# A change to a kernel

A Trainium2 kernel in Tile. Each change is traced through the code before it is run; then its result is given, and at the end why.

## The inputs

From the reference program:

~~~python
kernel_name = 'mk_sandwich_d1_jaxref_r4_75e187'
~~~

The reference program's inputs, by name, type and shape:

~~~text
L0_attn_hidden_states: float32 [8, 512, 1024]
L0_attn_Wq: float32 [1024, 1024]
L0_attn_Wk: float32 [1024, 1024]
L0_attn_Wv: float32 [1024, 1024]
L0_attn_Wo: float32 [1024, 1024]
L0_ffn_weight: float32 [1024, 1024]
L0_ffn_bias: float32 [1024]
L0_ffn_lora_A: float32 [3, 16, 1024]
L0_ffn_lora_B: float32 [3, 1024, 16]
L0_ffn_lora_start_indices: int32 [4]
~~~

## The kernel

This version passes the check below. Parts that the changes do not touch are left out, as marked.

~~~python
from collections import defaultdict
from contextlib import ExitStack
import concourse.bass as bass
import concourse.tile as tile
from concourse import mybir
from concourse.bass import ts
from concourse.masks import make_identity
from concourse._compat import with_exitstack
F32 = mybir.dt.float32
I32 = mybir.dt.int32
AF = mybir.ActivationFunctionType
ALU = mybir.AluOpType
PSUM = bass.MemoryType.PSUM
DRAM = bass.MemoryType.DRAM
P = 128
B, S, E = 8, 512, 1024
HEADS, HD = 16, 64
NT = S // P
NK = E // P
NH = NK // 2
HT = S // 2
NG = 2
HALF = 512
NLORA, RANK = 3, 16
NR = NLORA * RANK
EPS = 1e-5
MASK_VAL = -1e9
ALL = slice(None)
PRODUCTS = [
    ("L11", "R11", "a"),
    ("S2", "T2", "b"),
    ("S1", "T1", "c"),
    ("S3", "T3", "b"),
    ("L12", "R21", "a"),
    ("L22", "T4", "d"),
    ("S4", "R22", "c"),
]
NP = len(PRODUCTS)
GROUPS = {
    "P1": ("L11", "R11", "A"),
    "P2": ("L12", "R21", "c11"),
    "P3": ("S4", "R22", "A"),
    "P4": ("L22", "T4", "c21"),
    "P5": ("S1", "T1", "c22"),
    "P6": ("S2", "T2", "U"),
    "P7": ("S3", "T3", "c12"),
}
ORDER = ["P1", "P2", "P4", "P5", "P7", "P6", "P3"]
LAST = ["P1", "P6", "P5", "P7", "P2", "P4", "P3"]
SUB = 256
SUBS = {
    "P1": ("L11", "R11", "a"),
    "P2": ("L12", "R21", "a"),
    "P3": ("S4", "R22", "c"),
    "P4": ("L22", "T4", "d"),
    "P5": ("S1", "T1", "c"),
    "P6": ("S2", "T2", "b"),
    "P7": ("S3", "T3", "b"),
}
SLOTS = ["P6", "P1", "P3", "P5", "P4", "P7", "P2"]
QK = {"P1": "A", "P2": "B", "P6": "D", "P7": "E", "P4": "F", "P5": "D", "P3": "E"}
ACCS = {"a": 1, "b": 2, "c": 2, "d": 1}
SLOT_L = {"L11": 0, "L12": 1, "S3": 2, "L22": 3, "S1": 4, "S2": 5, "S4": 6}
SLOT_R = {"R11": 0, "R21": 1, "T3": 2, "R22": 3, "T1": 4, "T2": 5, "T4": 6}
SUM_R = ((4, 2, 0), (5, 3, 4), (6, 1, 5), (2, 3, 2))
SUM_L = ((4, 2, 3, ALU.add), (5, 4, 0, ALU.subtract), (2, 0, 2, ALU.subtract), (6, 1, 5, ALU.subtract))
LORA = {
    "P2": (0, (0, 1, 6)), "P3": (0, (2, 3, 7)), "P7": (1, (2, 3, 7)), "P4": (1, (4, 5, 8)),
}
LORA_SUB = {"P2": (0, 0), "P3": (0, 1), "P7": (1, 1), "P4": (1, 2)}
class Product:
    def __init__(self, nc, pool, tmp, shape, name, mm, dest):
        self.nc, self.pool, self.tmp, self.shape, self.name = nc, pool, tmp, shape, name
        self.mm, self.dest = mm, dest
        self.acc, self.t = {}, {}
    def product(self, n):
        a = PRODUCTS[n][2]
        first = a not in self.acc
        if first:
            self.acc[a] = self.pool.tile(self.shape, F32, tag="acc", name=f"acc{a}_{self.name}")
        self.mm(self.acc[a], n, first)
    def _tmp(self, n):
        self.t[n] = self.tmp.tile(self.shape, F32, tag=n, name=f"{n}_{self.name}")
        return self.t[n]
# ... lines 85 to 116 left out
):
    nc = tc.nc
    ctx.enter_context(tc.manual_schedule())
    const = ctx.enter_context(tc.tile_pool(name="const", bufs=1))
    dram = ctx.enter_context(tc.tile_pool(name="dram", bufs=1, space=DRAM))
    ident = const.tile([P, P], F32, name="ident")
    make_identity(nc, ident)
    eps = const.tile([P, 1], F32, name="eps")
    nc.gpsimd.memset(eps, EPS)
    eps_sd = const.tile([P, 1], F32, name="eps_sd")
    attn = [dram.tile([P, NG, 2, 7, 2, P], F32, name=f"attn_{b}") for b in range(B)]
    x1d = [dram.tile([P, NT, E], F32, name=f"x1_{b}") for b in range(B)]
    x1t = [dram.tile([P, NT, NK, P], F32, name=f"x1t_{b}") for b in range(B)]
    htd = [dram.tile([P, S], F32, name=f"ht_{b}") for b in range(B)]
    vd = [dram.tile([P, NT, E], F32, name=f"vd_{b}") for b in range(B)]
    xop = [dram.tile([P, 49, 2, 2, P], F32, name=f"xop_{n}") for n in range(B // 2)]
    wqk_d = [dram.tile([P, 49, 2, 2, P], F32, name=f"wqk_{g}") for g in range(NG)]
    w2_d = {n: dram.tile([P, 8, 49, 64], F32, name=f"{n}_d") for n in ("wo", "wf")}
    events = defaultdict(list)
    def run(tick, filler):
# ... lines 137 to 144 left out
        for e in evs:
            if not isinstance(e, tuple):
                e()
            elif e[0] == "post":
                e[1](next(got))
    def at(tick, fn, kind=None):
        events[tick].append((kind, fn) if kind else fn)
    def run_rest():
        for k in sorted(events):
            run(k, None)
        assert not events, sorted(events)
    N2 = len(GROUPS) * NP
    env = {}
    LW = {"wv": {}, "wo": {}, "wf": {}}
    RX = {}
    C = {}
    hts = {}
    role = {n: i for i, n in enumerate(("R11", "R21", "R12", "R22", "T1", "T2", "T4"))}
    def load_left(pool, src, n, tag):
        i, j = int(n[1]) - 1, int(n[2]) - 1
        t = LW["wv"]["S3" if n == "L21" else n] = pool.tile([P, 7, 2, SUB], F32, tag=tag, name=f"wv_{n}")
        nc.sync.dma_start(out=t[:, 0:4], in_=src[i, j])
    def sub_left(n, step, eng):
        t = LW["wv"][n]
        out, x, y, op = SUM_L[step]
        eng.tensor_tensor(t[:, out], t[:, x], t[:, y], op=op)
    def sum_left(pool, n, part, eng):
        W = LW["wv"]
        x, y, op = {
            "S1": ("S3", "L22", ALU.add), "S3": ("L11", "S3", ALU.subtract),
            "S2": ("S1", "L11", ALU.subtract), "S4": ("L12", "S2", ALU.subtract),
        }[n]
        c = slice(2 * part, min(2 * part + 2, 7))
        if n not in W:
            W[n] = pool.tile([P, 7, 2, SUB], F32, tag=n, name=f"wv_{n}")
        eng.tensor_tensor(W[n][:, c], W[x][:, c], W[y][:, c], op=op)
    def load_sums(pool, name, n, tag):
        t = LW[name][n] = pool.tile([P, 8, 7, 64], F32, tag=tag, name=f"{name}_{n}")
        nc.sync.dma_start(out=t, in_=w2_d[name][:, :, 7 * SLOT_L[n] : 7 * SLOT_L[n] + 7])
    def open_right(pool, q, n):
        RX[q, n] = pool.tile([P, 7, 2, P], F32, tag=f"g{role[n]}", name=f"{n}_{q}")
    def load_right(pool, q, n):
        g, h = int(n[1]) - 1, int(n[2]) - 1
        open_right(pool, q, n)
        if q < B:
            nc.sync.dma_start(out=RX[q, n], in_=attn[q][:, g, h])
            return
        src = x1t[q - B]
        nc.sync.dma_start(
            out=RX[q, n][:, 0:4].rearrange("p (t k) c n -> p t (k c n)", t=2),
            in_=src[:, 2 * h : 2 * h + 2, ts(g, NH), :].rearrange("p t k n -> p t (k n)"),
        )
    def sub_right(q, n, eng):
        t = RX[q, n]
        for out, x, y in SUM_R:
            eng.tensor_tensor(t[:, out], t[:, x], t[:, y], op=ALU.subtract)
    def sum_right(pool, q, n, eng, part=slice(0, 3)):
        x, y = {"T1": ("R12", "R11"), "T2": ("R22", "T1"), "T4": ("R21", "T2"), "T3": ("R22", "R12")}[n]
        if (q, n) in RX:
            pass
        elif n == "T3":
            RX[q, n] = RX[q, "R12"]
        else:
            open_right(pool, q, n)
        for c in (slice(0, 2), slice(2, 4), slice(4, 7))[part]:
            eng.tensor_tensor(RX[q, n][:, c], RX[q, x][:, c], RX[q, y][:, c], op=ALU.subtract)
    def next_roles():
        old = dict(role)
        for new, was in (("R11", "R11"), ("R21", "R21"), ("R12", "T4"), ("R22", "T1"),
                         ("T1", "R12"), ("T2", "T2"), ("T4", "R22")):
            role[new] = old[was]
    def open_c(q, tag):
        C[q, tag] = env["cp"].tile(
            [P, 2, HALF], F32, tag=tag, bufs=env["cbufs"] if tag[0] == "c" else 1, name=f"{tag}_{q}"
        )
    class Group:
        def __init__(self, q, g):
            self.q, self.name = q, f"{q}_{g}"
            self.L, self.R, self.tag = GROUPS[g]
            self.W = LW["wv" if q < 0 else "wo" if q < B else "wf"]
            self.lora = LORA.get(g) if q >= B else None
            self.acc, self.t, self.opened = {}, {}, False
        def product(self, p):
            l, r, a = SUBS[p]
            first = a not in self.acc
            if first:
                self.acc[a] = env["acc"].tile(
# ... lines 232 to 252 left out
        def dest(self, i, j):
            if not self.opened:
                self.opened = True
                open_c(self.q, self.tag)
            return C[self.q, self.tag][:, j, ts(i, SUB)]
        def drain(self, p):
            acc, t = self.acc, self.t
            add = lambda out, x, a: nc.vector.tensor_tensor(out, acc[a], x, op=ALU.add)
            if p == "P1":
                for n, k in (("p1", 1), ("u2", 2)):
                    t[n] = env["tmp"].tile([P, SUB], F32, tag=n, bufs=k, name=f"{n}_{self.name}")
# ... lines 264 to 271 left out
            elif p == "P3":
                add(self.dest(0, 1), t["u2"], "c")
    def combine(q, out, x, y, eng):
        for j in (ALL,) if eng is nc.vector else (0, 1):
            eng.tensor_tensor(C[q, out][:, j], C[q, x][:, j], C[q, y][:, j], op=ALU.add)
    COMBINE = (
        (18, nc.vector, "c11", "c11", "A"), (38, nc.gpsimd, "c21", "c21", "c12"),
        (45, nc.vector, "U", "U", "A"), (46, nc.vector, "c22", "c22", "U"),
        (47, nc.gpsimd, "c21", "c21", "U"), (48, nc.vector, "c12", "c12", "c22"),
        (52, nc.vector, "c22", "c22", "A"),
    )
    def products(q0, count, order):
        cur, before, todo = None, None, None
        def fill(q, g, p):
            nonlocal cur, before, todo
            if p == 0:
                before = cur
                cur = Group(q, order(q)[g]) if q < q0 + count else None
            name = SLOTS[p]
            group = before if name == "P3" else cur
            if group:
                group.product(name)
            if todo:
                todo[0].drain(todo[1])
            todo = (group, name) if group else None
        for n in range(count * N2 + 4):
            q, m = divmod(n, N2)
            g, p = divmod(m, NP)
            run(n, lambda q=q, g=g, p=p: fill(q0 + q, g, p))
    ln = {}
    def stats(key, srcs, step):
        small = env["small"]
        if step == 0:
            ln[key] = small.tile([P, 2, 6], F32, tag="bnst", name=f"bn_{key}")
        if step < 2:
            nc.vector.bn_stats(ln[key][:, step, :], srcs[step])
        if step == 1:
            mv = small.tile([P, 2], F32, tag="mv", name=f"mv_{key}")
            nc.vector.bn_aggr(mv, ln[key])
            ln[key] = mv
        if step == 2:
            mv = ln[key]
            sd = small.tile([P, 1], F32, tag="sd", name=f"sd_{key}")
            nc.scalar.activation(sd, mv[:, 1:2], AF.Sqrt, bias=eps, scale=1.0)
            ln[key] = mv, sd
        if step == 3:
            mv, sd = ln[key]
            rs = small.tile([P, 1], F32, tag="rstd", name=f"rstd_{key}")
            nc.vector.reciprocal(rs, sd)
            nb = small.tile([P, 1], F32, tag="nb", name=f"nb_{key}")
            nc.vector.tensor_scalar(nb, mv[:, 0:1], rs, -1.0, op0=ALU.mult, op1=ALU.mult)
            ln[key] = rs, nb
    def norm(key, dst, src):
        rs, nb = ln[key]
        nc.scalar.activation(dst, src, AF.Identity, bias=nb, scale=rs)
    stay, operands, early, psum = ExitStack(), ExitStack(), ExitStack(), ExitStack()
    right = lambda to, name, bufs=1: to.enter_context(
        tc.tile_pool(name=name, bufs=bufs, side="right")
# ... lines 330 to 334 left out
    ps_p = env["acc"] = psum.enter_context(tc.tile_pool(name="ps_p0", bufs=1, space=PSUM))
    ps_t = psum.enter_context(tc.tile_pool(name="ps_t0", bufs=2, space=PSUM))
    xp = early.enter_context(tc.tile_pool(name="xp", bufs=4))
    chp = early.enter_context(tc.tile_pool(name="ch0", bufs=2))
    xs = {}
    dve, pool = nc.vector, nc.gpsimd
    def load_x(b, t):
        xs[b, t] = xp.tile([P, E], F32, tag="x", name=f"x_{b}_{t}")
        nc.sync.dma_start(out=xs[b, t], in_=x[b, ts(t, P), :])
    def stats_x(b, t, step):
        stats(f"v{b}_{t}", [xs[b, t][:, ts(h, HALF)] for h in range(2)], step)
    def norm_x(b, t):
        for h in range(2):
            v = xs[b, t][:, ts(h, HALF)]
            norm(f"v{b}_{t}", v, v)
    def transpose_x(b, t, g):
        pt = ps_t.tile([P, NH, P], F32, tag="tp", name=f"ptx_{b}_{t}_{g}")
        for k in range(NH):
            nc.tensor.transpose(pt[:, k, :], xs[b, t][:, ts(NH * g + k, P)], ident)
        return pt
    def keep_x(b, t, g, pt):
        h, c = divmod(t, 2)
        n = f"R{g + 1}{h + 1}"
        if c == 0:
            open_right(gvp, b - B, n)
        nc.scalar.copy(
            RX[b - B, n][:, 2 * c : 2 * c + 2], pt[:, :, :].rearrange("p (k c) n -> p k c n", k=2)
        )
    def store_operand(b, n):
        m = SLOT_R[n]
        nc.sync.dma_start(out=xop[b // 2][:, 7 * m : 7 * m + 7, b % 2], in_=RX[b - B, n])
    def store_v(b, tag, half, h):
        nc.sync.dma_start(out=vd[b][:, 2 * h : 2 * h + 2, ts(half, HALF)], in_=C[b - B, tag])
    def plan_x(b, base):
# ... lines 369 to 375 left out
        for n, k in (("R11", 11), ("R21", 18), ("R12", 25), ("R22", 32)):
            g, h = int(n[1]) - 1, int(n[2]) - 1
            for c in range(2):
                t = 2 * h + c
                at(base + k + c, lambda t=t, g=g: transpose_x(b, t, g), "pe")
                at(base + k + c, lambda pt, t=t, g=g: keep_x(b, t, g, pt), "post")
            at(base + k + 3, lambda n=n: sub_right(b - B, n, pool))
        for n, k in (("T1", 38), ("T2", 45), ("T4", 52), ("T3", 63)):
            eng = dve if n in ("T1", "T3") else pool
            for m in range(3):
                at(
                    base + k + (m if eng is dve else 0),
                    lambda n=n, m=m, eng=eng: sum_right(gvp, b - B, n, eng, slice(m, m + 1)),
                )
        for n, k in (
            ("R11", 18), ("R21", 25), ("R22", 40), ("T1", 44), ("T2", 54), ("T4", 60), ("T3", 69)
        ):
            at(base + k, lambda n=n: store_operand(b, n))
    def prepare(t):
        for m in range(4):
            stats_x(0, t, m)
        norm_x(0, t)
    tags = {"L11": "L11", "L12": "L12", "L22": "L22", "L21": "S3"}
    nc.scalar.activation(eps_sd, eps, AF.Sqrt)
    for n in (0, 1, "L11", 2, 3, "L12", "L22", "L21"):
        if isinstance(n, int):
            load_x(0, n)
        else:
            load_left(wvp if n == "L21" else wvl, wv, n, tags[n])
    for t in range(2):
        prepare(t)
    for g in range(2):
        for t in range(2):
            keep_x(0, t, g, transpose_x(0, t, g))
    for k in range(4):
        sub_left("L11", k, dve)
    sub_right(-B, "R11", dve)
    at(0, lambda: sub_right(-B, "R21", dve))
    for t in (2, 3):
        at(t - 2, lambda t=t: prepare(t))
    for k in range(4):
        at(2 + k // 2, lambda k=k: sub_left("L12", k, dve))
    for g in range(2):
        for t in (2, 3):
            at(3 + 2 * g + t - 2, lambda t=t, g=g: transpose_x(0, t, g), "pe")
            at(3 + 2 * g + t - 2, lambda pt, t=t, g=g: keep_x(0, t, g, pt), "post")
    for k, n in ((5, "R12"), (7, "R22")):
        at(k, lambda n=n: sub_right(-B, n, dve))
    for k, n in ((6, "T1"), (8, "T2"), (9, "T4"), (21, "T3")):
        for m in range(3):
            at(k + m // 2, lambda n=n, m=m: sum_right(gvp, -B, n, dve, slice(m, m + 1)))
    for k, n in ((11, "L22"), (13, "S3")):
        for m in range(4):
            at(k + m // 2, lambda n=n, m=m: sub_left(n, m, dve))
    for k, n, eng in ((16, "S1", dve), (24, "S3", dve), (29, "S2", dve), (34, "S4", pool)):
        for m in range(4):
            at(k + m, lambda n=n, m=m, eng=eng: sum_left(wvp, n, m, eng))
    for n, k in (("R11", 1), ("R21", 4), ("R22", 9), ("T1", 12), ("T2", 13), ("T4", 16), ("T3", 30)):
        at(k, lambda n=n: store_operand(0, n))
    for b in range(B):
        base = b * N2
        if b + 1 < B:
            plan_x(b + 1, base)
        for k, *op in COMBINE:
            at(base + k, lambda b=b, op=op: combine(b - B, *op[1:], op[0]))
        for k, tag, half, h in ((22, "c11", 0, 0), (53, "c21", 1, 0), (54, "c12", 1, 1), (57, "c22", 0, 1)):
            at(base + k, lambda b=b, tag=tag, half=half, h=h: store_v(b, tag, half, h))
    def plan_sums(pool, name, src, dst, ticks):
        cell = {}
        def load():
            t = cell["t"] = (pool["ch"] if pool is work2 else pool).tile([P, 7, 7, 64], F32, tag="chunk", name=f"wc_{name}")
            nc.sync.dma_start(out=t[:, 0:4, 0:4], in_=src)
        def sums(m):
            t = cell["t"]
            out, x, y, op = SUM_L[m % 4]
            if m < 4:
                out, x, y = (t[:, i, 0:4] for i in (out, x, y))
            else:
                out, x, y = (t[:, :, i] for i in (out, x, y))
            nc.gpsimd.tensor_tensor(out, x, y, op=op)
        def store():
            nc.sync.dma_start(out=dst, in_=cell["t"][:, :, :, :].rearrange("p r s n -> p (r s) n"))
        first, step, last = ticks
        at(first, load)
        for m in range(8):
            at(first + (4 if pool is chp else 3) + int(m * step), lambda m=m: sums(m))
        at(last, store)
    def plan_part(pool, name, n, ticks):
        if name in NG_NAMES:
            g, (k, w, half) = NG_NAMES[name], (n // 4, n // 2 % 2, n % 2)
            src, dst = wqk[g, k, w, half], wqk_d[g][:, :, k, w, ts(half, 64)]
        else:
            k, c = divmod(n, 4)
            src = {"wo": wo, "wf": wf}[name][k, c]
            dst = w2_d[name][:, n]
        plan_sums(pool, f"{name}_{n}", src, dst, ticks)
    NG_NAMES = {"g0": 0, "g1": 1}
    for n, b in enumerate((1, 2, 3, 3, 4, 5, 6, 7)):
        base = b * N2 + (22 if n == 3 else 0)
        plan_part(chp, "g0", n, (base, 1, base + 12))
    at((B - 1) * N2 + 34, lambda: start_ring())
    UQ = NG * B // 2
    PAIRS = B
    phase_a, streams, work2 = ExitStack(), ExitStack(), {}
    def start_ring():
        early.close()
        work2["ring"] = streams.enter_context(tc.tile_pool(name="ring", bufs=9))
        for n in range(8):
            load_slot(n)
    slots = {}
    def load_slot(n):
        if n >= UQ * N2:
            return
        u, m = divmod(n, N2)
        g, bp = divmod(u, B // 2)
        l, r, _ = GROUPS[list(QK)[m // NP]]
        sl, sr, _ = PRODUCTS[m % NP]
        slots[n] = []
        for tag, src, i in (
            ("ls", wqk_d[g], 7 * SLOT_L[l] + SLOT_L[sl]), ("xs", xop[bp], 7 * SLOT_R[r] + SLOT_R[sr])
        ):
            t = work2["ring"].tile([P, 2, 2, P], F32, tag=tag, name=f"{tag}_{n}")
            nc.sync.dma_start(out=t, in_=src[:, i])
            slots[n].append(t)
    CU = {}
    def open_cu(u, tag):
        CU[u, tag] = cq.tile([P, 2, 2, 2, 2, P], F32, tag=tag, name=f"{tag}_q{u}")
    def quad_group(u, m):
        n0 = u * N2 + m * NP
        def mm(acc, p, first):
            ls, xs_ = slots.pop(n0 + p)
            for w in range(2):
                for k in range(2):
                    nc.tensor.matmul(
                        acc[:, :, w, :], lhsT=ls[:, k, w, :], rhs=xs_[:, :, k, :],
                        start=(first and w == 0 and k == 0), stop=True, skip_group_check=True,
                    )
        name = list(QK)[m]
        opened = []
        def dest(i, j):
            if not opened:
                opened.append(1)
                open_cu(u, QK[name])
            return CU[u, QK[name]][:, i, j]
        return Product(nc, ps_p, pw, [P, 2, 2, P], f"q{u}_{name}", mm, dest)
    def add_cu(u, out, x, i, eng):
        o, x = CU[u, out][:, i], CU[u, x][:, i]
        eng.tensor_tensor(o, o, x, op=ALU.add)
    qk = {}
    m = {}
    def rotate(u, j, q, step, eng=None):
        e, o = (CU[u, n][:, q] for n in (("B", "F"), ("E", "D"))[j])
        ev, ov = (v.rearrange("p j s w n -> p j (s w) n") for v in (e, o))
        tab = [
            v[:, j * HT : (j + 1) * HT].rearrange("p (j n) -> p j n", j=2).unsqueeze(2)
            .broadcast_to([P, 2, 4, P]) for v in (cos, sin)
        ]
        if step in (0, 2):
            i, v = step // 2, (ov, ev)[step // 2]
            m[i, q] = pw.tile([P, 2, 4, P], F32, tag=f"m{i}", bufs=2 - i, name=f"m{i}_{u}_{j}_{q}")
            nc.vector.tensor_tensor(m[i, q], v, tab[1], op=ALU.mult)
        elif step in (1, 3):
            v = (ov, ev)[step // 2]
            nc.vector.tensor_tensor(v, v, tab[0], op=ALU.mult)
        elif step == 4:
            eng.tensor_tensor(ev, ev, m[0, q], op=ALU.add)
            eng.tensor_tensor(ov, ov, m[1, q], op=ALU.add)
        else:
            for h in range(4):
                i = 2 * q + h // 2
                if (u, i) not in qk:
                    qk[u, i] = work2["qk"].tile([P, NT, 2, 2, P], F32, tag="qk", name=f"qk_{u}_{i}")
                for c, v in ((0, e), (1, o)):
                    r = (h % 2) * HD + c * 32
                    nc.sync.dma_start(
                        out=qk[u, i][r : r + 32, 2 * j : 2 * j + 2], in_=v[h * 32 : (h + 1) * 32]
                    )
    def plan_unit(u, base):
        dve, pool = nc.vector, nc.gpsimd
        end = u + 1 == UQ
        for k, eng, out, x in (
            (15, pool, "B", "A"), (22, pool, "A", "D"), (29, pool, "E", "A"), (36, pool, "F", "E"),
        ):
            for i in range(2):
                at(base + k, lambda out=out, x=x, i=i, eng=eng: add_cu(u, out, x, i, eng))
        for k, i, out, x in (
            (43, 0, "A", "D"), (44, 0, "D", "E"), (44, 1, "A", "D"), (45, 1, "D", "E"),
            (49 if end else 50, 0, "E", "A"), (51, 1, "E", "A"),
        ):
            at(base + k, lambda out=out, x=x, i=i: add_cu(u, out, x, i, dve))
        for j, q, ticks in (
            (0, 0, (38, 39, 40, 41, 42, 44)),
            (0, 1, (41, 42, 45, 46, 47, 49) if end else (46, 47, 48, 49, 50, 52)),
            (1, 0, (46, 47, 49, 49, 49, 49) if end else
                   (48, 49, 51, 51, 51, 52) if u == 0 else (52, 53, 54, 55, 56, 58)),
            (1, 1, (52, 53, 54, 55, 56, 58) if end else (57, 58, 59, 60, 61, 63)),
        ):
            eng = dve if (end or u == 0) and j and not q else pool
            for step in range(6):
                at(base + ticks[step], lambda j=j, q=q, s=step, e=eng: rotate(u, j, q, s, e))
    ops = {}
    class Pair:
        def __init__(self, u, n):
            self.u = u
            self.i, self.s = divmod(n, 2)
            self.g, bp = divmod(u, B // 2)
            self.b = 2 * bp + self.s
            self.name = f"{u}_{n}"
            self.pr, self.sm, self.ps = {}, {}, {}
        def load(self):
            self.v = work2["v"].tile([P, NT, P], F32, tag="v", name=f"v_{self.name}")
            nc.sync.dma_start(out=self.v, in_=vd[self.b][:, :, ts(NH * self.g + self.i, P)])
        def scores(self, qbs):
            qT, kT = (qk[self.u, self.i][:, :, self.s, w] for w in range(2))
            if self.u + 1 == UQ and qbs[0] == 3:
                ps = [
                    ps_p.tile([P, S], F32, tag="acc", name=f"s_{self.name}_{qbs[0]}_{j}") for j in range(2)
                ]
            else:
                ps = ps_s.tile([P, 2, S], F32, tag="s", name=f"s_{self.name}_{qbs[0]}")
                ps = [ps[:, j, :] for j in range(2)]
            at = 0
            for qb in qbs:
                L = (qb + 1) * P
                for j in range(2):
                    r = slice(j * HD, (j + 1) * HD)
                    nc.tensor.matmul(
                        ps[j][:, at : at + L],
                        lhsT=qT[r, qb],
                        rhs=kT[r, : qb + 1],
# ... lines 606 to 610 left out
        def exps(self, qbs):
            pr = work2["work"].tile([P, 2, S], F32, tag="pr", bufs=4, name=f"pr_{self.name}_{qbs[0]}")
            at = 0
            for qb in qbs:
                L = (qb + 1) * P
                v = self.pr[qb] = pr[:, :, at : at + L]
                at += L
                nm = work2["small"].tile([P, 2], F32, tag="nm", name=f"nm_{self.name}_{qb}")
                sm = self.sm[qb] = work2["small"].tile([P, 2], F32, tag="sm", name=f"sm_{self.name}_{qb}")
                for j in range(2):
                    nc.vector.tensor_tensor_reduce(
# ... lines 622 to 626 left out
                        op0=ALU.add,
                        op1=ALU.min,
                        accum_out=nm[:, j : j + 1],
                    )
# ... lines 631 to 634 left out
        def scale(self, qbs):
            for qb in qbs:
                rs = work2["small"].tile([P, 2], F32, tag="rs", name=f"rs_{self.name}_{qb}")
                nc.vector.reciprocal(rs, self.sm[qb])
                for j in range(2):
                    v = self.pr[qb][:, j, :]
                    nc.scalar.mul(v, v, rs[:, j : j + 1])
        def transpose(self, qbs):
            if qbs[0] == 0:
                self.pT = [
                    work2["work"].tile([P, NT, S], F32, tag="pT", name=f"pT_{self.name}_{j}")
                    for j in range(2)
                ]
            self.pt = []
            for j in range(2):
                pt = ps_t.tile([P, NT, P], F32, tag="tp", name=f"ptp_{self.name}_{qbs[0]}_{j}")
                n = 0
                for qb in qbs:
                    for kb in range(qb + 1):
                        nc.tensor.transpose(pt[:, n, :], self.pr[qb][:, j, ts(kb, P)], ident)
                        n += 1
                self.pt.append(pt)
        def keep(self, qbs):
            for j in range(2):
                act = j == 0 and (self.u + 1 < UQ or qbs[0] != 2)
                copy = nc.scalar.copy if act else nc.vector.tensor_copy
                if qbs[0] == 0:
                    copy(self.pT[j][:, 0, 0 : 2 * P], self.pt[j][:, 0:2, :])
                    copy(self.pT[j][:, 1, P : 2 * P], self.pt[j][:, 2, :])
                else:
                    (qb,) = qbs
                    copy(self.pT[j][:, : qb + 1, ts(qb, P)], self.pt[j][:, : qb + 1, :])
        def values(self):
            self.po = po = ps_v.tile([P, S], F32, tag="v", name=f"po_{self.name}")
            for kb in range(NT):
                for j in range(2):
                    nc.tensor.matmul(
                        po[j * HD : (j + 1) * HD, kb * P :],
                        lhsT=self.v[:, kb, ts(j, HD)],
                        rhs=self.pT[j][:, kb, kb * P :],
                        start=(kb == 0),
                        stop=(kb == NT - 1),
                    )
        def store(self):
            key = self.b, self.g
            if key not in ops:
                ops[key] = work2["ops"].tile(
                    [P, 2, 4, 2, P], F32, tag="ops", bufs=2, name=f"ops_{self.b}_{self.g}"
                )
            kq, i = divmod(self.i, 2)
            nc.vector.tensor_copy(
                ops[key][:, :, kq : kq + 3 : 2, i, :],
                self.po[:, :].rearrange("p (h t n) -> p h t n", h=2, t=2),
            )
        def sum(self, step):
            t, name = ops[self.b, self.g], f"opt_{self.b}_{self.g}"
            if step == 0:
                self.t = work2["ops"].tile([P, 2, 3, 2, P], F32, tag="opt", bufs=1, name=name)
            part = lambda i: t[:, :, i] if i < 4 else self.t[:, :, i - 4]
            if step < 4:
                out, x, y = SUM_R[step]
                nc.gpsimd.tensor_tensor(part(out), part(x), part(y), op=ALU.subtract)
            else:
                nc.sync.dma_start(out=attn[self.b][:, self.g, :, 0:4], in_=t)
                nc.sync.dma_start(out=attn[self.b][:, self.g, :, 4:7], in_=self.t)
        def plan(self, base, last=12, alone=False):
            A, B2, C3 = (0, 1), (2,), (3,)
            at(base - 4, self.load)
            for k, qbs in ((0, A), (2, B2), (4, C3)):
                at(base + k - alone, lambda qbs=qbs: self.scores(qbs), "pe")
                at(base + k - alone, lambda _, qbs=qbs: self.exps(qbs), "post")
            for k, qbs in ((6, A), (8, B2), (10, C3)):
                at(base + k - (4 if alone else 2), lambda qbs=qbs: self.scale(qbs))
                at(base + k, lambda qbs=qbs: self.transpose(qbs), "pe")
                at(base + k, lambda _, qbs=qbs: self.keep(qbs), "post")
            at(base + last, self.values, "pe")
            at(base + last, lambda _: self.store(), "post")
            if self.i == NH - 1:
                for m, k in enumerate((14, 15, 16, 17, 19)):
                    at(base + k, lambda m=m: self.sum(m))
    products(-B, B, lambda q: ORDER)
    psum.close()
    operands.close()
    late = {k - (B * N2 + 4): events[k] for k in sorted(events)}
    events.clear()
    events.update(late)
    cq, pw, trig = (
        streams.enter_context(tc.tile_pool(name=name, bufs=1)) for name in ("cq", "pw", "trig")
    )
    ps_p = phase_a.enter_context(tc.tile_pool(name="ps_p", bufs=3, space=PSUM))
    ps_s = phase_a.enter_context(tc.tile_pool(name="ps_s", bufs=1, space=PSUM))
    ps_t = phase_a.enter_context(tc.tile_pool(name="ps_t", bufs=2, space=PSUM))
    ps_v = phase_a.enter_context(tc.tile_pool(name="ps_v", bufs=1, space=PSUM))
    cos = trig.tile([P, S], F32, name="cos")
    sin = trig.tile([P, S], F32, name="sin")
    idx_sb = const.tile([P, B + 2], F32, name="idx_sb")
    sel = const.tile([P, B], F32, name="sel")
    def start_attention():
        stay.close()
        for name, bufs in (("small", 4), ("ops", 2), ("qk", 5), ("v", 3), ("work", 2), ("ac", 1), ("ch", 1)):
            work2[name] = right(phase_a, name, bufs)
        ac = work2["ac"]
        mask = work2["mask"] = ac.tile([P, S], F32, name="mask")
        nc.sync.dma_start(out=cos, in_=rope[0])
        nc.sync.dma_start(out=sin, in_=rope[1])
        nc.gpsimd.memset(mask, 0.0)
        nc.gpsimd.affine_select(
            out=mask[:, S - P :], in_=mask[:, S - P :], compare_op=ALU.is_ge, fill=MASK_VAL,
            base=0, pattern=[[-1, P]], channel_multiplier=1,
        )
        select_adapters(ac)
    def select_adapters(ac):
        nc.sync.dma_start(out=idx_sb, in_=lora_idx)
        st_i = ac.tile([P, 4], I32, name="st_i")
        nc.sync.dma_start(out=st_i, in_=starts.to_broadcast([P, 4]))
        st_f = ac.tile([P, 4], F32, name="st_f")
        nc.vector.tensor_copy(st_f, st_i)
        le = ac.tile([P, 4, B], F32, name="le")
        for n in range(4):
            nc.vector.tensor_scalar(
                le[:, n, :], idx_sb[:, 2:], st_f[:, n : n + 1], None, op0=ALU.is_ge
            )
        low = ac.tile([P, B], F32, name="low")
        nc.vector.tensor_scalar(low, le[:, 0, :], -1.0, 2.0, op0=ALU.mult, op1=ALU.add)
        nc.vector.tensor_tensor(low, low, le[:, 1, :], op=ALU.mult)
        nc.vector.tensor_tensor(low, low, le[:, 0, :], op=ALU.add)
        nc.vector.tensor_scalar(sel, le[:, 3, :], 3.0, None, op0=ALU.add)
        nc.vector.tensor_tensor(sel, sel, low, op=ALU.subtract)
        nc.vector.tensor_tensor(sel, sel, le[:, 2, :], op=ALU.mult)
        nc.vector.tensor_tensor(sel, sel, low, op=ALU.add)
        nc.vector.tensor_scalar(sel, sel, idx_sb[:, 0:1], None, op0=ALU.is_equal)
    at(10, start_attention)
    todo = [(w, n) for w in ("g1", "wo", "wf") for n in range(8)]
    for u in range(UQ + 1):
        for k in (16,) if u == 0 else (9, 19, 29) if u < UQ else (20, 32):
            base = u * N2 + k
            plan_part(work2, *todo.pop(0), (base, 0.5, base + 7))
    assert not todo
    cur, before = None, None
    def unit_product(n):
        nonlocal cur, before
        u, m = divmod(n, N2)
        m, p = divmod(m, NP)
        if p == 0:
            before, cur = cur, quad_group(u, m)
        cur.product(p)
        if p:
            cur.drain(p)
        elif before:
            before.drain(NP)
        load_slot(n + 8)
    for u in range(UQ + 1):
        base = u * N2
        if u < UQ:
            plan_unit(u, base)
        if 0 < u < UQ - 1:
            for n in range(PAIRS):
                Pair(u - 1, n).plan(base + 10 + (n * N2 + PAIRS // 2) // PAIRS)
        elif u == UQ - 1:
            for n in range(PAIRS):
                Pair(u - 1, n).plan(base + 9 + 5 * n, last=11)
            for n in range(PAIRS):
                Pair(u, n).plan(base + 51 + 6 * n, alone=True)
        if u < UQ:
            for n in range(base, base + N2):
                run(n, lambda n=n: unit_product(n))
        else:
            run(base, lambda: cur.drain(NP))
            for k in range(base + 1, base + 10):
                run(k, None)
            streams.close()
            wop = tc.alloc_tile_pool(name="w2", bufs=1)
            gp = tc.alloc_tile_pool(name="g2", bufs=1)
            for k, n in ((14, "R11"), (16, "R12"), (18, "R22"), (20, "R21")):
                at(base + k, lambda n=n: load_right(gp, 0, n))
            for k, n in ((24, "L11"), (30, "L12"), (36, "L22"), (42, "S1")):
                at(base + k, lambda n=n: load_sums(wop, "wo", n, n))
            for k, n in ((26, "T1"), (30, "T2"), (34, "T4"), (38, "T3")):
                for m in range(3):
                    at(base + k + m, lambda n=n, m=m: sum_right(gp, 0, n, nc.gpsimd, slice(m, m + 1)))
            run_rest()
    phase_a.close()
    with ExitStack() as a:
        wop2 = a.enter_context(tc.tile_pool(name="w2b", bufs=1, side="right"))
        cp = a.enter_context(tc.tile_pool(name="cp", bufs=1, side="right"))
        lc = a.enter_context(tc.tile_pool(name="lc", bufs=1, side="right"))
        rows = a.enter_context(tc.tile_pool(name="rows", bufs=3, side="right"))
        small = a.enter_context(tc.tile_pool(name="small2", bufs=3, side="right"))
        tmp = a.enter_context(tc.tile_pool(name="tmp2", bufs=1, side="right"))
        ps_p = a.enter_context(tc.tile_pool(name="ps_p2", bufs=1, space=PSUM))
        ps_t = a.enter_context(tc.tile_pool(name="ps_t2", bufs=2, space=PSUM))
        env.update(acc=ps_p, cp=cp, tmp=tmp, small=small, cbufs=2)
        la_sb = lc.tile([P, NK, HD], F32, name="la_sb")
        nc.gpsimd.memset(la_sb, 0.0)
        nc.sync.dma_start(out=la_sb[:, :, 0:NR], in_=lora_a.rearrange("(k p) r -> p k r", p=P))
        lb_sb = lc.tile([P, E], F32, name="lb_sb")
        nc.gpsimd.memset(lb_sb, 0.0)
        env["lb"] = lb_sb
        nc.sync.dma_start(out=lb_sb[0:NR, :], in_=lora_b)
        nc.sync.dma_start(out=lb_sb[HD : HD + NR, :], in_=lora_b)
        nc.sync.dma_start(out=lb_sb[NR : NR + 1, :], in_=bias)
        NQ = 2 * B
        hto = {}
        def load_ht(b):
            t = hts[b] = lc.tile([P, 9, P], F32, tag="htb", name=f"htb_{b}")
            nc.sync.dma_start(out=t[:, 0:4], in_=htd[b][:, :].rearrange("p (t n) -> p t n", t=NT))
        def sub_ht(b):
            t = hts[b]
            nc.gpsimd.tensor_tensor(t[:, 4:6], t[:, 0:2], t[:, 2:4], op=ALU.subtract)
            nc.gpsimd.tensor_tensor(t[:, 6:9], t[:, 0:6:2], t[:, 1:6:2], op=ALU.subtract)
        def halves(q, t):
            h, j = divmod(t, 2)
            tags = (("c11", "c21"), ("c12", "c22") if q + 1 == NQ else ("c22", "c12"))[h]
            return [C[q, tag][:, j, :] for tag in tags]
        row = {}
        def load_row(q, t):
            row[q, t] = rows.tile([P, E], F32, tag="row", name=f"row_{q}_{t}")
            src = x[q, ts(t, P), :] if q < B else x1d[q - B][:, t, :]
            nc.sync.dma_start(out=row[q, t], in_=src)
        def add_row(q, t, h):
            c = halves(q, t)[h]
            nc.gpsimd.tensor_tensor(c, c, row[q, t][:, ts(h, HALF)], op=ALU.add)
        def store_rows(q, t):
            for h, c in enumerate(halves(q, t)):
                dst = x1d[q][:, t, ts(h, HALF)] if q < B else out[q - B, ts(t, P), ts(h, HALF)]
                nc.sync.dma_start(out=dst, in_=c)
        xT = {}
        def transpose_x1(q, t, g):
            if (q, t // 2) not in xT:
                xT[q, t // 2] = cp.tile([P, 2, NK, P], F32, tag="xT", name=f"xT_{q}_{t // 2}")
            pt = ps_t.tile([P, NH, P], F32, tag="tp", name=f"ptf_{q}_{t}_{g}")
            for k in range(NH):
                nc.tensor.transpose(pt[:, k, :], row[q, t][:, ts(NH * g + k, P)], ident)
            return pt
        def keep_x1(q, t, g, pt):
            nc.scalar.copy(xT[q, t // 2][:, t % 2, ts(g, NH), :], pt)
        def lora_in(q, h):
            ph = ps_t.tile([P, NH, P], F32, tag="tp", name=f"ph_{q}_{h}")
            for k in range(NK):
                r = (k % 2) * HD
                nc.tensor.matmul(
                    ph[r : r + HD, 0:2, :], lhsT=la_sb[:, k, :], rhs=xT[q, h][:, :, k, :],
                    start=(k < 2), stop=(k >= NK - 2),
                )
            return ph
        def lora_keep(q, h, ph):
            ht = hto[q, h] = lc.tile([P, 2 * P], F32, tag="ht", name=f"ht_{q}_{h}")
            nc.vector.tensor_scalar(
                ht, ph[:, 0:2, :], sel[:, q : q + 1], idx_sb[:, 1:2], op0=ALU.mult, op1=ALU.add
            )
        def store_x1(q, h):
            nc.sync.dma_start(out=htd[q][:, h * 2 * P : (h + 1) * 2 * P], in_=hto[q, h])
            nc.sync.dma_start(out=x1t[q][:, 2 * h : 2 * h + 2], in_=xT[q, h])
        def plan_right(q, base):
            at(base + 6, next_roles)
            for n, k in (("R11", 10), ("R21", 17), ("R12", 24), ("R22", 31)):
                at(base + k, lambda n=n: load_right(gp, q, n))
                if q >= B:
                    at(base + k + 4, lambda n=n: sub_right(q, n, nc.gpsimd))
            for n, k in (("T1", 38), ("T2", 45), ("T4", 52), ("T3", 63)):
                eng = nc.vector if q >= B and n in ("T1", "T3") else nc.gpsimd
                for m in range(3):
                    at(
                        base + k + (m if eng is nc.vector else 0),
                        lambda n=n, m=m, eng=eng: sum_right(gp, q, n, eng, slice(m, m + 1)),
                    )
        def plan_left(base):
            for n, k in zip(("L11", "L12", "L22", "S1", "S3", "S2", "S4"), (10, 22, 34, 46, 56, 64, 72)):
                pool = wop2 if n in ("S3", "S2", "S4") else wop
                at(base + k, lambda n=n, pool=pool: load_sums(pool, "wf", n, n))
        def plan_rows(q, base):
            for t in range(NT):
# ... lines 907 to 915 left out
                if q < B:
# ... lines 917 to 923 left out
                    for g in range(2):
                        at(k + 20 + g, lambda t=t, g=g: transpose_x1(q, t, g), "pe")
                        at(k + 20 + g, lambda pt, t=t, g=g: keep_x1(q, t, g, pt), "post")
                    if t % 2:
                        at(k + 23, lambda t=t: lora_in(q, t // 2), "pe")
                        at(k + 23, lambda ph, t=t: lora_keep(q, t // 2, ph), "post")
                        at(k + 26, lambda t=t: store_x1(q, t // 2))
        def plan_last(q, base):
            def ready(t, h):
                key = f"y{q}_{t}"
                if key not in ln:
                    ln[key] = small.tile([P, 2, 6], F32, tag="bnst", name=f"bn_{key}")
                nc.vector.bn_stats(ln[key][:, h, :], halves(q, t)[h])
            def moments_of(t):
                key = f"y{q}_{t}"
                mv = small.tile([P, 2], F32, tag="mv", name=f"mv_{key}")
                nc.vector.bn_aggr(mv, ln[key])
                sd = small.tile([P, 1], F32, tag="sd", name=f"sd_{key}")
                nc.scalar.activation(sd, mv[:, 1:2], AF.Sqrt, bias=eps, scale=1.0)
                ln[key] = mv, sd
            def end(t, h, eng):
                key = f"y{q}_{t}"
                c = halves(q, t)[h]
                norm(key, c, c)
                eng.tensor_tensor(c, c, row[q, t][:, ts(h, HALF)], op=ALU.add)
                nc.sync.dma_start(out=out[q - B, ts(t, P), ts(h, HALF)], in_=c)
            def sum_c12(j):
                nc.vector.tensor_tensor(
                    C[q, "c12"][:, j, :], C[q, "A"][:, j, :], C[q, "U"][:, j, :], op=ALU.add
                )
            dve, pool = nc.vector, nc.gpsimd
            for t in range(3):
                at(base + 34, lambda t=t: load_row(q, t))
            for t in range(2):
                at(base + 46 + t, lambda t=t: [ready(t, 0), ready(t, 1), moments_of(t)])
                at(base + 47 + t, lambda t=t: [stats(f"y{q}_{t}", None, 3), end(t, 0, pool), end(t, 1, pool)])
            at(base + 48, lambda: [load_row(q, 3), ready(2, 1)])
            at(base + 49, lambda: [sum_c12(0), ready(2, 0), moments_of(2), ready(3, 1)])
            at(base + 52, lambda: [sum_c12(1), ready(3, 0), moments_of(3), stats(f"y{q}_2", None, 3),
                                   stats(f"y{q}_3", None, 3)])
            at(base + 53, lambda: [end(2, 0, pool), end(2, 1, dve), end(3, 0, pool), end(3, 1, dve)])
        load_sums(wop2, "wo", "S3", "S3")
        for n, k in (("S2", 3), ("S4", 9)):
            at(k, lambda n=n: load_sums(wop2, "wo", n, n))
        for q in range(NQ):
            base = q * N2
            if q + 1 < NQ:
                plan_right(q + 1, base)
# ... lines 972 to 975 left out
            if q == B - 1:
                plan_left(base)
            dve, pool = nc.vector, nc.gpsimd
            for k, e, res, l, r in (
                (18, dve, "c11", "c11", "A"), (38, pool, "c21", "c21", "c12"), (45, dve, "U", "U", "A"),
                (46, dve, "c22", "c22", "U"), (47, pool, "c21", "c21", "U"),
                (48, dve, "c12", "c12", "c22"), (52, dve, "c22", "c22", "A"),
            ) if q + 1 < NQ else (
                (18, dve, "U", "U", "A"), (31, dve, "c12", "c12", "U"), (33, dve, "U", "U", "c22"),
                (34, pool, "c22", "c22", "c12"), (39, pool, "c11", "c11", "A"),
                (45, dve, "c21", "c21", "c12"),
            ):
                at(base + k, lambda a=(q, res, l, r, e): combine(*a))
# ... lines 989 to 996 left out
_OUTS = [((B, S, E), "float32")]
def _shape_constants():
# ... lines 999 to 1003 left out
    rope = np.stack([np.tile(np.cos(ang).T, (4, 1)), np.tile(np.sin(ang).T, (4, 1))])
# ... lines 1005 to 1022 left out
):
# ... lines 1024 to 1026 left out
    def by_octets(w):
        w = np.asarray(w).reshape(2, 2, 2, P, NG, 2, 4, HD // 2, 2)
        w = w.transpose(4, 2, 3, 8, 0, 5, 1, 6, 7).reshape(NG, 2, P, 4, 4, 2, 64)
        return w.transpose(0, 1, 5, 2, 3, 4, 6)
    def by_quarters(w):
        w = np.asarray(w).reshape(2, 2, 2, P, 2, 2, SUB)
        return w.transpose(4, 0, 3, 5, 1, 2, 6).reshape(2, 2, P, 4, 2, SUB)
    def by_parts(w):
        w = w.reshape(2, 2, P, 4, 2, 4, 64).transpose(4, 5, 2, 0, 1, 3, 6)
        return w.reshape(2, 4, P, 4, 4, 64)
# ... lines 1037 to 1052 left out
    for name, a in given.items():
        a = np.ascontiguousarray(a)
        arrays[f"in_{name}_dram"] = a
        args.append(
            nc.dram_tensor(
# ... lines 1058 to 1060 left out
    for i, (shape, dtype) in enumerate(_OUTS):
        args.append(
            nc.dram_tensor(
# ... lines 1064 to 1071 left out
~~~

## The check

Each version is built for the chip and then run in the instruction-level simulator with its race detector on. The run must end, and the outputs must be finite and agree with the reference within bounds. A version can fail by a data race, a semaphore race, a deadlock, NaN or inf, wrong values, a read of memory that it has not written, or a refusal by the build. The simulator fills memory that was never written with NaN and refuses most reads of bytes that still belong to an earlier tile. Tile gives a tile its slot at its first write; tiles of one tag take their slots in the order in which the code first writes them, while other ready work may be reordered; a deadlock over slots is found when the kernel is built. The race detector takes semaphore waits and drains, with what follows from them, as order. Queue order serves between TensorE's matmuls and transposes, except in the row-tile case below; on another engine it does not order a compute instruction's write after an earlier compute instruction's read, whatever the distance. It also counts as data races, when nothing orders them, two engines on one PSUM bank and 32-partition quadrant, reads included; two matmuls from different row tiles of one tiling mode into one bank and quadrant; and two Pool instructions in which different Q7 cores both read or both write the same 16 partitions, the cores being counted from each operand's start partition. A wait on an engine's compute instruction covers its earlier compute instructions. Most reads of SBUF or PSUM bytes last written under another tensor's name are refused, padding included.

## Change 1, to the kernel above

~~~diff
--- before.py
+++ after.py
@@ -409,12 +409,13 @@
             keep_x(0, t, g, transpose_x(0, t, g))
     for k in range(4):
         sub_left("L11", k, dve)
+    for n in ("L12", "L22", "S3"):
+        for k in range(4):
+            sub_left(n, k, pool)
     sub_right(-B, "R11", dve)
     at(0, lambda: sub_right(-B, "R21", dve))
     for t in (2, 3):
         at(t - 2, lambda t=t: prepare(t))
-    for k in range(4):
-        at(2 + k // 2, lambda k=k: sub_left("L12", k, dve))
     for g in range(2):
         for t in (2, 3):
             at(3 + 2 * g + t - 2, lambda t=t, g=g: transpose_x(0, t, g), "pe")
@@ -424,10 +425,7 @@
     for k, n in ((6, "T1"), (8, "T2"), (9, "T4"), (21, "T3")):
         for m in range(3):
             at(k + m // 2, lambda n=n, m=m: sum_right(gvp, -B, n, dve, slice(m, m + 1)))
-    for k, n in ((11, "L22"), (13, "S3")):
-        for m in range(4):
-            at(k + m // 2, lambda n=n, m=m: sub_left(n, m, dve))
-    for k, n, eng in ((16, "S1", dve), (24, "S3", dve), (29, "S2", dve), (34, "S4", pool)):
+    for k, n, eng in ((13, "S1", dve), (18, "S3", dve), (25, "S2", dve), (30, "S4", pool)):
         for m in range(4):
             at(k + m, lambda n=n, m=m, eng=eng: sum_left(wvp, n, m, eng))
     for n, k in (("R11", 1), ("R21", 4), ("R22", 9), ("T1", 12), ("T2", 13), ("T4", 16), ("T3", 30)):
@@ -440,7 +438,7 @@
             at(base + k, lambda b=b, op=op: combine(b - B, *op[1:], op[0]))
         for k, tag, half, h in ((22, "c11", 0, 0), (53, "c21", 1, 0), (54, "c12", 1, 1), (57, "c22", 0, 1)):
             at(base + k, lambda b=b, tag=tag, half=half, h=h: store_v(b, tag, half, h))
-    def plan_sums(pool, name, src, dst, ticks):
+    def plan_sums(pool, name, src, dst, ticks, eng=nc.gpsimd):
         cell = {}
         def load():
             t = cell["t"] = (pool["ch"] if pool is work2 else pool).tile([P, 7, 7, 64], F32, tag="chunk", name=f"wc_{name}")
@@ -452,7 +450,7 @@
                 out, x, y = (t[:, i, 0:4] for i in (out, x, y))
             else:
                 out, x, y = (t[:, :, i] for i in (out, x, y))
-            nc.gpsimd.tensor_tensor(out, x, y, op=op)
+            eng.tensor_tensor(out, x, y, op=op)
         def store():
             nc.sync.dma_start(out=dst, in_=cell["t"][:, :, :, :].rearrange("p r s n -> p (r s) n"))
         first, step, last = ticks
@@ -460,7 +458,7 @@
         for m in range(8):
             at(first + (4 if pool is chp else 3) + int(m * step), lambda m=m: sums(m))
         at(last, store)
-    def plan_part(pool, name, n, ticks):
+    def plan_part(pool, name, n, ticks, eng=nc.gpsimd):
         if name in NG_NAMES:
             g, (k, w, half) = NG_NAMES[name], (n // 4, n // 2 % 2, n % 2)
             src, dst = wqk[g, k, w, half], wqk_d[g][:, :, k, w, ts(half, 64)]
@@ -468,11 +466,11 @@
             k, c = divmod(n, 4)
             src = {"wo": wo, "wf": wf}[name][k, c]
             dst = w2_d[name][:, n]
-        plan_sums(pool, f"{name}_{n}", src, dst, ticks)
+        plan_sums(pool, f"{name}_{n}", src, dst, ticks, eng)
     NG_NAMES = {"g0": 0, "g1": 1}
-    for n, b in enumerate((1, 2, 3, 3, 4, 5, 6, 7)):
-        base = b * N2 + (22 if n == 3 else 0)
-        plan_part(chp, "g0", n, (base, 1, base + 12))
+    for n in range(8):
+        base = min(n + 1, B - 1) * N2
+        plan_part(chp, "g0", n, (base, 1, base + 12), pool if n < B - 1 else dve)
     at((B - 1) * N2 + 34, lambda: start_ring())
     UQ = NG * B // 2
     PAIRS = B
@@ -560,14 +558,15 @@
                 at(base + k, lambda out=out, x=x, i=i, eng=eng: add_cu(u, out, x, i, eng))
         for k, i, out, x in (
             (43, 0, "A", "D"), (44, 0, "D", "E"), (44, 1, "A", "D"), (45, 1, "D", "E"),
-            (49 if end else 50, 0, "E", "A"), (51, 1, "E", "A"),
+            (49 if end else 50, 0, "E", "A"), (51 if u else 56, 1, "E", "A"),
         ):
             at(base + k, lambda out=out, x=x, i=i: add_cu(u, out, x, i, dve))
         for j, q, ticks in (
             (0, 0, (38, 39, 40, 41, 42, 44)),
-            (0, 1, (41, 42, 45, 46, 47, 49) if end else (46, 47, 48, 49, 50, 52)),
+            (0, 1, (41, 42, 45, 46, 47, 49) if end else
+                   (42, 46, 47, 48, 49, 51) if u == 0 else (46, 47, 48, 49, 50, 52)),
             (1, 0, (46, 47, 49, 49, 49, 49) if end else
-                   (48, 49, 51, 51, 51, 52) if u == 0 else (52, 53, 54, 55, 56, 58)),
+                   (49, 50, 51, 52, 53, 55) if u == 0 else (52, 53, 54, 55, 56, 58)),
             (1, 1, (52, 53, 54, 55, 56, 58) if end else (57, 58, 59, 60, 61, 63)),
         ):
             eng = dve if (end or u == 0) and j and not q else pool
@@ -708,10 +707,14 @@
                 at(base + k, lambda qbs=qbs: self.transpose(qbs), "pe")
                 at(base + k, lambda _, qbs=qbs: self.keep(qbs), "post")
             at(base + last, self.values, "pe")
-            at(base + last, lambda _: self.store(), "post")
+            if alone:
+                last += 2
+                at(base + last, self.store)
+            else:
+                at(base + last, lambda _: self.store(), "post")
             if self.i == NH - 1:
-                for m, k in enumerate((14, 15, 16, 17, 19)):
-                    at(base + k, lambda m=m: self.sum(m))
+                for m, k in enumerate((1, 2, 3, 4, 6)):
+                    at(base + last + k, lambda m=m: self.sum(m))
     products(-B, B, lambda q: ORDER)
     psum.close()
     operands.close()
@@ -766,7 +769,7 @@
     at(10, start_attention)
     todo = [(w, n) for w in ("g1", "wo", "wf") for n in range(8)]
     for u in range(UQ + 1):
-        for k in (16,) if u == 0 else (9, 19, 29) if u < UQ else (20, 32):
+        for k in () if u == 0 else (9, 19, 29) if u < UQ else (6, 22, 38):
             base = u * N2 + k
             plan_part(work2, *todo.pop(0), (base, 0.5, base + 7))
     assert not todo
~~~

### Trace

1. The hunks in order.
 a. `sub_left` for L12, L22 and S3 moves from DVE events to 12 Pool instructions before tick 0 (tiles `wv_*`).
 b. The `sum_left` ticks become 13, 18, 25, 30 (tags S1, S3, S2, S4).
 c. `plan_sums` and `plan_part` gain `eng`.
 d. The g0 parts take bases `min(n+1, 7)*49`, and part 7 runs on DVE (tag `chunk` of `ch0`).
 e. In `plan_unit` with u == 0, the `("E","A")` add of half 1 goes to tick 56, and the rotates (0,1) and (1,0) get new ticks (tags A to F, m0, m1).
 f. `Pair.plan`: with `alone`, the store runs two ticks later; sums follow `last`.
 g. `todo` is shared out as 0 for u = 0, 3 for u = 1..7 and 3 at u = 8 (tag `chunk` of `ch`).

2. Item a: are the operands there? The loads of L11, L12, L22 and L21 (kept under key "S3") are issued above the new loop, so every `LW["wv"][n]` exists. Elements 0..3 come from the DMA, and `SUM_L` writes 4, 5, 2, 6 from written ones. All are SBUF fp32, legal on Pool. Pool waits for those DMAs, and they wait for no Pool work. Closed.

3. Item b: S1 = S3 + L22 at 13..16. S3 is rewritten at 18..21, after S1's reads at 16. S2 = S1 - L11 at 25..28, S4 = L12 - S2 at 30..33. With `ORDER`, P5 starts at tick 21, P7 at 28, P6 at 35 and P3 at 42, so each left operand is written earlier in code than its first product. P4 reads L22 from 14, finished before tick 0. Closed.

4. Items c and d: the names `pool` and `dve` in the loop are the outer ones, `nc.gpsimd` and `nc.vector`. Part 0 has base 49, part 3 base 196, and parts 6 and 7 both base 343. `ch0` has 2 slots, so both chunks fit; part 5's store is at 294+12 = 306. Sums run at 347..354, stores at 355, and `start_ring` at 343+34 = 377 closes the pool and reads `wqk_d[0]` after all eight stores. DVE may do the SBUF add and subtract. Closed.

5. Item g: 21 + 3 = 24 entries, so `assert not todo` holds. The last g1 part loads at 147+19 and stores at 173; `load_slot(n + 8)` first reaches u = 4 at tick 188. Part wo_7 falls in u = 6, before `load_sums` at base 392+24. The wf parts at 392+6, +22, +38 store by +45 inside `run_rest`, before `phase_a.close()`. Closed.

6. Item f: with `alone`, values at +12, store at +14, next pair's values at +18, so the one `ps_v` slot is free again. Sums run at +15..+18 and the DMA at +20; the next pair's first sum is at 6+15 = 21, so the single `opt` slot is handed over after the DMA. With `last=11` and spacing 5, pair 6's DMA and pair 7's step 0 share a tick, with pair 6 planned first. Every sum follows its store. Closed.

7. Item e, the rotates. For u = 0, (0,1) writes m0 at 42, after F's last add at 36, and reads it at 49; m1 is written at 47 and read at 49. (1,0) writes m0 at 49 and m1 at 51, and reads both at 53. m0 has two slots; m1 is used 40-42, 47-49, 51-53, 59-61, one at a time. D's half 0 is final at 44, before step 0 at 49. E's half 0 is final at 50, before step 2 at 51. The qk DMAs at 55 precede the pair at 59. Closed.

8. Item e, the moved add: `o, x = CU[u, out][:, i], CU[u, x][:, i]` at tick 56 reads the unit-0 tile of tag A on DVE. Its result in E is needed at 59 by rotate (1,1), so that side is in order. But who takes A's slot next? The pool `cq` has `bufs=1`, and `QK["P1"]` is "A", so unit 1's first group (ticks 49..55) opens `CU[1, "A"]` at its first `dest`. At which tick is that?

9. `Product.drain` is among the lines left out, so the tick has to be bounded from printed ones. Lower bound: at 45, `("D","E")` must still find the old E while P3's group has run since 42, so `dest` opens no earlier than about group tick 3. The old adds at 50 and 51 are group ticks 1 and 2 of unit 1, just ahead of it.

10. Upper bound: in `PRODUCTS`, accumulator c holds S1·T1 from product 2, and product 6 adds S4·R22 to it. The output that needs S1·T1 alone, U3 + P5, must therefore read c before `product(6)`. `unit_product` calls `cur.product(p)` and then `cur.drain(p)`, so that read is in drain(5) at the latest, group tick 5. All its terms are known once product 3 has been added to b, so it is a finished quadrant and its natural target is `dest(1, 1)`. Likewise a is finished by product 4. So `CU[1, "A"]` is very probably first written at ticks 52..54, before 56.

11. Consequence: that first write needs the single A slot, whose unit-0 tile is released only after its last reader, now the add at 56. The drain reads PSUM, which Pool cannot do; the printed `drain` of `Group` uses `nc.vector`. If `Product` does the same, both stand on the VectorE queue, which the Trainium skill's TensorE and PSUM pages call strict FIFO. The write at about 53 waits for an add that stands behind it. `tc.manual_schedule()` suggests that the code's order is kept, so nothing would hoist the add. For u ≥ 1 the add stays at 51, ahead of the write.

12. Weighing: items a to d, f, g and the rotates close on their ticks. The moved read of A is the one place where a last read passes the next first write of a one-slot tag. What stays uncertain is the unseen `Product.drain`, should it keep every quadrant back until drain(7), and whether the builder may hoist the add. The expectation is a slot deadlock found at build, between the unit-1 A tile and the add at tick 56.

Verdict before the run: it deadlocks (chance of passing: 21 in 100).

### Result

The version deadlocked.

~~~text
DeadlockException: Deadlock detected!
Tile A_q1_3858 (needed by I-3859, InstTensorTensor from kernel.py::87) is waiting for a slot of tag 'A' of pool 'cq' (bufs=1); all of that tag's slots are held by A_q0_3262.
If the tiles on a line above must be live at the same time, raise bufs= for their tag or give some of them another tag.
  line 1070, in kernel: with tile.TileContext(nc) as tc:
~~~

## Trying a fix

Step 11 of the trace found this fault. The waiting `A_q1_3858` is unit 1's first write of tag A, by I-3859 at line 87; the holder `A_q0_3262` is unit 0's tile, kept alive in the one-slot tag A of pool `cq` by the E/A add that change 1 put at tick 56.

~~~diff
--- before.py
+++ after.py
@@ -559,5 +559,5 @@
         for k, i, out, x in (
             (43, 0, "A", "D"), (44, 0, "D", "E"), (44, 1, "A", "D"), (45, 1, "D", "E"),
-            (49 if end else 50, 0, "E", "A"), (51 if u else 56, 1, "E", "A"),
+            (49 if end else 50, 0, "E", "A"), (51, 1, "E", "A"),
         ):
             at(base + k, lambda out=out, x=x, i=i: add_cu(u, out, x, i, dve))
~~~

At tick 51 the last read of unit 0's A comes where the passing kernel had it, ahead of unit 1's first write; units after 0 keep that tick in both versions. E's half 1 stays ready for rotate (1,1) at 57. The new rotate ticks keep one m1 tile and at most two m0 tiles live, and no space is added. What remains is a fault in the other moved work that the deadlock hid, such as the later stores or the regrouped chunks; their ticks close on paper. Chance of passing: 88 in 100.

The patched version passed the check.

The run confirms that the add at 51 releases unit 0's A tile in time, and that no second fault was behind the deadlock. It does not prove the other moved hunks one by one, fixes no exact tick for the first write, and the patched version was not run on a chip. The patch cures the fault. It gives up the later tick of this one add, while the new rotate ticks stay. No other printed place needs mending.

## Why change 1 failed

A slot of a `bufs=1` tag passes on only after the old tile's last use, here the E/A add. Where both stand on one engine's queue and nothing moves that use forward, it has to stand in the code before the new tile's first write; change 1 put it at tick 56, behind that write. Under `tc.manual_schedule()` nothing moved the add forward; that the ordering keeps it behind is likely, and so is that the waiting instruction belongs to `Product.drain`, which is left out. Before the change, tick 51 protected these lines.

On a chip. The build stops while the instructions are being ordered, so no program exists and nothing reaches a chip.

The trace in hindsight. The expectation of a deadlock was right. Steps 8 to 11 decided it, and they hold. Step 10's range "52..54" rested on the left-out `Product.drain` and was marked as such; the failure at 56 and the pass at 51 both fit it, without fixing the exact tick. Step 11 guessed the drain's engine and that nothing hoists the add; the message confirms an InstTensorTensor waiting for the slot, but prints no engine. Neither doubt named in step 12 saved the build. The trace named no second fault, and the patched version's pass showed none.

To carry over. When a manually scheduled read of a tile in a `bufs=1` tag is moved later, find the tick at which the next tile of that tag is first written, here in the next unit's first group, and keep the last use of the old tile ahead of it in code order, or give the tag another slot if there is space.
